# Order of the GpSimd set-up memsets at the start of the fused cross-attention and FFN kernel

A Trainium2 kernel in raw Bass, reviewed for correctness before it was run.

## The reference

~~~python
import numpy as np
import jax
import jax.numpy as jnp
def _softmax(x, axis=-1):
    return jax.nn.softmax(x, axis=axis)
def _gelu(x):
    return jax.nn.gelu(x, approximate=True)
def _silu(x):
    return jax.nn.silu(x)
def _sigmoid(x):
    return jax.nn.sigmoid(x)
def _layernorm(x, axis=-1, eps=1e-05):
    m = jnp.mean(x, axis=axis, keepdims=True)
    v = jnp.var(x, axis=axis, keepdims=True)
    return (x - m) / jnp.sqrt(v + eps)
def _scatter_add(tgt, idx, src, axis=0):
    return tgt.at[idx].add(src)
def _segment_sum(src, seg, n):
    return jax.ops.segment_sum(src, seg, n)
kernel_name = 'mk_xattn_ffn_d1_seqx_r8_0ba293'
def setup_inputs(seed: int=0):
    np.random.seed(seed)
    _w = jnp.asarray
    def _rec_inputs():
        import jax
        import jax.numpy as jnp
        _rk = jax.random.key(seed)
        x = -0.000125 + 0.9999 * jax.random.normal(jax.random.fold_in(_rk, 1), (32, 64, 512), jnp.float32)
        _lenS = 64 - jax.random.randint(jax.random.fold_in(_rk, 7), (32,), 0, max(1, 64 // 4) + 1, jnp.int32)
        _lenS2 = 64 - jax.random.randint(jax.random.fold_in(_rk, 8), (32,), 0, max(1, 64 // 4) + 1, jnp.int32)
        _ctx_4096P = jax.random.normal(jax.random.fold_in(_rk, 11), (32, 16, 512), jnp.float32)
        _ctx_4096c = jax.random.dirichlet(jax.random.fold_in(_rk, 511), 0.3 * jnp.ones((16,), jnp.float32), (32, 64))
        _ctx_4096t = jnp.einsum('bsk,bkd->bsd', _ctx_4096c, _ctx_4096P)
        _ctx_4096t = _ctx_4096t * jax.lax.rsqrt(jnp.mean(jnp.square(_ctx_4096t)) + 1e-12) * 0.953939
        ctx_4096 = -1.52775e-05 + 0.999936 * (_ctx_4096t + 0.3 * jax.random.normal(jax.random.fold_in(_rk, 611), (32, 64, 512), jnp.float32))
        return (x, ctx_4096)
    x, ctx_4096 = _rec_inputs()
    def _L0_xattn_setup():
        import jax, jax.numpy as jnp
        import numpy as np
        NUM_HEADS = 8
        def _proj(W, b, x):
            return jnp.einsum('oi,bil->bol', W, x) + b[:, None]
        key = jax.random.key(seed)
        ks = jax.random.split(key, 11)
        B, D, L = (16, 64, 512)
        s = 1.0 / np.sqrt(D).astype(np.float32)
        return {'x_query': jax.random.normal(ks[0], (B, D, L), jnp.float32), 'x_key': jax.random.normal(ks[1], (B, D, L), jnp.float32), 'x_value': jax.random.normal(ks[2], (B, D, L), jnp.float32), 'Wq': jax.random.normal(ks[3], (D, D), jnp.float32) * s, 'bq': jax.random.normal(ks[4], (D,), jnp.float32) * 0.01, 'Wk': jax.random.normal(ks[5], (D, D), jnp.float32) * s, 'bk': jax.random.normal(ks[6], (D,), jnp.float32) * 0.01, 'Wv': jax.random.normal(ks[7], (D, D), jnp.float32) * s, 'bv': jax.random.normal(ks[8], (D,), jnp.float32) * 0.01, 'Wo': jax.random.normal(ks[9], (D, D), jnp.float32) * s, 'bo': jax.random.normal(ks[10], (D,), jnp.float32) * 0.01}
    _L0_xattn_all = _L0_xattn_setup()
    _L0_xattn_in = {k: v for k, v in _L0_xattn_all.items() if k in ('Wq', 'bq', 'Wk', 'bk', 'Wv', 'bv', 'Wo', 'bo')}
    del _L0_xattn_all
    def _L0_ffn_setup():
        import jax, jax.numpy as jnp
        import numpy as np
        GROUP_SIZE = 128
        def dequantize(imatrix, scales, zeros, group_size, out_dtype):
            rs = jnp.repeat(scales, group_size, axis=0)
            rz = jnp.repeat(zeros, group_size, axis=0)
            return ((imatrix.astype(rs.dtype) - rz.astype(rs.dtype)) * rs).astype(out_dtype)
        key = jax.random.key(seed)
        ks = jax.random.split(key, 10)
        H, I, G = (512, 1792, GROUP_SIZE)
        B, S = (4, 256)
        x = jax.random.normal(ks[0], (B, S, H), dtype=jnp.float32)
        gate_w = jax.random.randint(ks[1], (H, I), 0, 16, dtype=jnp.int32)
        gate_z = jax.random.randint(ks[2], (H // G, I), 0, 16, dtype=jnp.int32)
        gate_s = jax.random.uniform(ks[3], (H // G, I), dtype=jnp.float32) * 0.01
        up_w = jax.random.randint(ks[4], (H, I), 0, 16, dtype=jnp.int32)
        up_z = jax.random.randint(ks[5], (H // G, I), 0, 16, dtype=jnp.int32)
        up_s = jax.random.uniform(ks[6], (H // G, I), dtype=jnp.float32) * 0.01
        down_w = jax.random.randint(ks[7], (I, H), 0, 16, dtype=jnp.int32)
        down_z = jax.random.randint(ks[8], (I // G, H), 0, 16, dtype=jnp.int32)
        down_s = jax.random.uniform(ks[9], (I // G, H), dtype=jnp.float32) * 0.01
        return {'x': x, 'gate_w': gate_w, 'gate_z': gate_z, 'gate_s': gate_s, 'up_w': up_w, 'up_z': up_z, 'up_s': up_s, 'down_w': down_w, 'down_z': down_z, 'down_s': down_s}
    _L0_ffn_all = _L0_ffn_setup()
    _L0_ffn_in = {k: v for k, v in _L0_ffn_all.items() if k in ('gate_w', 'gate_z', 'gate_s', 'up_w', 'up_z', 'up_s', 'down_w', 'down_z', 'down_s')}
    del _L0_ffn_all
    return {'x': x, 'ctx_4096': ctx_4096, 'L0_xattn_Wq': _L0_xattn_in['Wq'], 'L0_xattn_bq': _L0_xattn_in['bq'], 'L0_xattn_Wk': _L0_xattn_in['Wk'], 'L0_xattn_bk': _L0_xattn_in['bk'], 'L0_xattn_Wv': _L0_xattn_in['Wv'], 'L0_xattn_bv': _L0_xattn_in['bv'], 'L0_xattn_Wo': _L0_xattn_in['Wo'], 'L0_xattn_bo': _L0_xattn_in['bo'], 'L0_ffn_gate_w': _L0_ffn_in['gate_w'], 'L0_ffn_gate_z': _L0_ffn_in['gate_z'], 'L0_ffn_gate_s': _L0_ffn_in['gate_s'], 'L0_ffn_up_w': _L0_ffn_in['up_w'], 'L0_ffn_up_z': _L0_ffn_in['up_z'], 'L0_ffn_up_s': _L0_ffn_in['up_s'], 'L0_ffn_down_w': _L0_ffn_in['down_w'], 'L0_ffn_down_z': _L0_ffn_in['down_z'], 'L0_ffn_down_s': _L0_ffn_in['down_s']}
def reference(x, ctx_4096, L0_xattn_Wq, L0_xattn_bq, L0_xattn_Wk, L0_xattn_bk, L0_xattn_Wv, L0_xattn_bv, L0_xattn_Wo, L0_xattn_bo, L0_ffn_gate_w, L0_ffn_gate_z, L0_ffn_gate_s, L0_ffn_up_w, L0_ffn_up_z, L0_ffn_up_s, L0_ffn_down_w, L0_ffn_down_z, L0_ffn_down_s):
    import jax
    import jax.numpy as jnp
    def _L0_xattn_ref(x_query, x_key, x_value, Wq, bq, Wk, bk, Wv, bv, Wo, bo):
        import jax, jax.numpy as jnp
        import numpy as np
        NUM_HEADS = 8
        def _proj(W, b, x):
            return jnp.einsum('oi,bil->bol', W, x) + b[:, None]
        B, D, L = x_query.shape
        h = NUM_HEADS
        Lh = L // h
        q = _proj(Wq, bq, x_query)
        k = _proj(Wk, bk, x_key)
        v = _proj(Wv, bv, x_value)
        qh = q.reshape(B, D, h, Lh).transpose(2, 0, 1, 3)
        kh = k.reshape(B, D, h, Lh).transpose(2, 0, 1, 3)
        vh = v.reshape(B, D, h, Lh).transpose(2, 0, 1, 3)
        scale = 1.0 / jnp.sqrt(jnp.asarray(Lh, x_query.dtype))
        scores = jnp.einsum('hbdk,hbek->hbde', qh, kh) * scale
        p = jax.nn.softmax(scores, axis=-1)
        xh = jnp.einsum('hbde,hbek->hbdk', p, vh)
        x = xh.transpose(1, 2, 0, 3).reshape(B, D, L)
        return _proj(Wo, bo, x)
    def _L0_ffn_ref(x, gate_w, gate_z, gate_s, up_w, up_z, up_s, down_w, down_z, down_s):
        import jax, jax.numpy as jnp
        import numpy as np
        GROUP_SIZE = 128
        def dequantize(imatrix, scales, zeros, group_size, out_dtype):
            rs = jnp.repeat(scales, group_size, axis=0)
            rz = jnp.repeat(zeros, group_size, axis=0)
            return ((imatrix.astype(rs.dtype) - rz.astype(rs.dtype)) * rs).astype(out_dtype)
        dt = x.dtype
        gate_proj = dequantize(gate_w, gate_s, gate_z, GROUP_SIZE, dt)
        up_proj = dequantize(up_w, up_s, up_z, GROUP_SIZE, dt)
        down_proj = dequantize(down_w, down_s, down_z, GROUP_SIZE, dt)
        gate = jax.nn.silu(jnp.dot(x, gate_proj))
        up = jnp.dot(x, up_proj)
        return jnp.dot(gate * up, down_proj)
    x = x + _L0_xattn_ref(_layernorm(x, axis=-1), ctx_4096, ctx_4096, L0_xattn_Wq, L0_xattn_bq, L0_xattn_Wk, L0_xattn_bk, L0_xattn_Wv, L0_xattn_bv, L0_xattn_Wo, L0_xattn_bo)
    x = x + _L0_ffn_ref(_layernorm(x, axis=-1), L0_ffn_gate_w, L0_ffn_gate_z, L0_ffn_gate_s, L0_ffn_up_w, L0_ffn_up_z, L0_ffn_up_s, L0_ffn_down_w, L0_ffn_down_z, L0_ffn_down_s)
    return x
_drawn_inputs = setup_inputs
def setup_inputs(seed=0):
    import zlib
    import numpy as np
    out = dict(_drawn_inputs(seed))
    spreads = {}
    factors = {'L0_xattn_bq': 22.105, 'L0_xattn_bk': 8.0, 'L0_xattn_bv': 8.0, 'L0_xattn_bo': 6.107}
    for name, (base, spread) in spreads.items():
        noise = np.random.default_rng([zlib.crc32(name.encode()), seed]).standard_normal(out[name].shape)
        drawn = base * np.exp(spread * noise) if base else spread * noise
        out[name] = jnp.asarray(drawn.astype(out[name].dtype))
    for name, factor in factors.items():
        out[name] = (out[name] * factor).astype(out[name].dtype)
    return out
~~~

## The kernel before

This version passed the check below.

Parts that the change does not touch are left out, as marked.

~~~python
from contextlib import ExitStack
import concourse.bass as bass
from concourse import mybir
F32 = mybir.dt.float32
F32R = mybir.dt.float32r
I32 = mybir.dt.int32
ALU = mybir.AluOpType
ACT = mybir.ActivationFunctionType
AX_X = mybir.AxisListType.X
P = 128
EPS = 1e-5
def xattn_ffn(nc, x, ctx, Wq, bq, Wk, bk, Wv, bv, Wo, bo,
              gate_w, gate_z, gate_s, up_w, up_z, up_s, down_w, down_z, down_s, out):
    B, D, L = x.shape
    Lh = 64
    NC = L // P
    NT = B * D // P
    I = gate_w.shape[1]
    NG = L // P
    NI = I // P
    CT = 4
    NCH = NT // CT
    CR = CT * P
    NS = NCH * NI
    SCALE = 1.0 / Lh ** 0.5
    assert 2 * D == P and L == 512 and CT == NC == NG and NI % 2 == 0 and down_w.shape == (I, L)
    PRE = CT
# ... lines 28 to 32 left out
    LATE = 11
    PLACES = 4 * NS + LATE
    PER = 4 * NI
# ... lines 36 to 82 left out
    NB = NI // 2
    add_after = {1: 5, 5: 6, 6: 7, 12: 8, 14: 9, 20: 10, 22: 11, 28: 12, 30: 13}
    sub_after = {q: divmod(k, 2) for k, q in enumerate((0, 10, 11, 15, 20, 25, 26, 30, 36, 41, 42, 48, 53, 55))}
    with ExitStack() as keep:
        def sem(name):
            return keep.enter_context(nc.semaphore(name))
        def sb(name, shape, dt=F32, stack=keep):
            return stack.enter_context(nc.sbuf_tensor(name, shape, dt))
# ... lines 91 to 101 left out
        with ExitStack() as s3:
            ctx_pre = sb("ctx_pre", [P, PRE, L], F32, s3)
        hr = sb("hr", [P, 2, 2, CR], F32R)
        with ExitStack() as s4:
            sg = sb("sg", [P, 2, NG, NI], F32, s4)
            ab = sb("ab", [P, 2, NG, NI], F32, s4)
            sp_ = sb("sp_", [P, 2, NG, NI], F32, s4)
            fl = sb("fl", [P, 2, NI], F32, s4)
            big = sb("big", [P, 2, 2, NI], F32, s4)
        t_sb = sb("t_sb", [P, 2, CR])
        u_sb = sb("u_sb", [P, CR])
        ctx_sb = sb("ctx_sb", [P, 2, L])
        xn = sb("xn", [P, 2, L])
        xn2 = sb("xn2", [P, 2, L])
        wraw = xn2[0:D, 0, 0:4 * D].rearrange("o (m i) -> o m i", m=4)
        s_raw = xn2[:, 1, 0:2 * P].rearrange("r (a p) -> r a p", a=2)
        b_row = xn2[:, 1, 2 * P:2 * P + 4 * D].rearrange("a (m o) -> a m o", m=4)
        b_hi, b_two, pick_r = (xT[:, 1, 0, 0, i * P:(i + 1) * P] for i in range(3))
        pick, ones = (xn2[:, 0, i * P:(i + 1) * P] for i in (2, 3))
        qkT = sb("qkT", [P, 2, 2 * NC * D])
        v_sb = sb("v_sb", [P, 2, 2, 4 * Lh])
        e_sb = sb("e_sb", [P, 2, 2, NC, D])
        aT = sb("aT", [P, 2, 4 * D])
        ident = sb("ident", [P, P])
        wT = sb("wT", [P, 4, D])
        warm = sb("warm", [P, 1])
        bqk = sb("bqk", [P, 2, D])
        bvo = sb("bvo", [P, 2])
        ratio = sb("ratio", [P, 2, NG - 1, NI])
        half_g = sb("half_g", [P, NI])
        last_u = sb("last_u", [P, NI])
        sd = sb("sd", [P, NI, NC])
        st6 = sb("st6", [P, 2, 6])
        mv = sb("mv", [P, 2, NT, 2])
        ve = sb("ve", [P, 2, NT])
        rs = sb("rs", [P, 2, NT])
        nm = sb("nm", [P, 2, NT])
        power = sb("power", [P, 1])
        mx = sb("mx", [P, 2 * NC])
        sm = sb("sm", [P, 2 * NC])
        ri = sb("ri", [P, 2 * NC])
        z_out = nc.dram_tensor("z_out", [2, NG * I], F32)
        banks = keep.enter_context(nc.psum_tensor("banks", [P, 8, 512], F32))
        G_BANK, U_BANK, RING_BANK = (0, 2), (1, 3), 4
        s_wsm, s_wsm2, s_bias, s_bvo, s_sc, s_id, s_warm, s_row = (
            sem(n) for n in ("s_wsm", "s_wsm2", "s_bias", "s_bvo", "s_sc", "s_id", "s_warm", "s_row"))
        s_x = [sem(f"s_xin{t}") for t in range(NT)]
        s_ctxp = [sem(f"s_ctxp{t}") for t in range(PRE)]
        s_ctx = [sem(f"s_ctx{i}") for i in range(2)]
        s_wgu = [sem(f"s_wgu{k}") for k in range(2 * NB)]
        s_zgu = [sem(f"s_zgu{k}") for k in range(2 * NB)]
        s_wd = [sem(f"s_wd{i}") for i in range(NB)]
        s_zd = [sem(f"s_zd{i}") for i in range(2)]
        s_zraw, s_zneg, s_zout, s_dif = sem("s_zraw"), sem("s_zneg"), sem("s_zout"), sem("s_dif")
        s_tr, s_tr2, s_trs, s_wT, s_prep, s_scl, s_low, s_inv, s_brow, s_bqk = (
            sem(n) for n in ("s_tr", "s_tr2", "s_trs", "s_wT", "s_prep", "s_scl", "s_low", "s_inv", "s_brow", "s_bqk"))
        s_st = [sem(f"s_st{m}") for m in range(2)]
        s_ag = [sem(f"s_ag{m}") for m in range(2)]
        s_ve = [sem(f"s_ve{m}") for m in range(2)]
        s_rs = [sem(f"s_rs{m}") for m in range(2)]
        s_nm = [sem(f"s_nm{m}") for m in range(2)]
        s_xn, s_xnp, s_xn2, s_xn2p, s_pr = (sem(n) for n in ("s_xn", "s_xnp", "s_xn2", "s_xn2p", "s_pr"))
        s_bQK, s_bS, s_bV, s_bM, s_bA = (sem(n) for n in ("s_bQK", "s_bS", "s_bV", "s_bM", "s_bA"))
        s_qk, s_qka, s_two, s_mx, s_sub, s_exp, s_sum, s_ri, s_p = (
            sem(n) for n in ("s_qk", "s_qka", "s_two", "s_mx", "s_sub", "s_exp", "s_sum", "s_ri", "s_p"))
        s_v, s_aT, s_x1 = sem("s_v"), sem("s_aT"), sem("s_x1")
        s_full, s_free, s_xhi = sem("s_full"), sem("s_free"), sem("s_xhi")
        s_G = [sem(f"s_G{i}") for i in range(2)]
        s_U = [sem(f"s_U{i}") for i in range(2)]
        s_Gs = [sem(f"s_Gs{i}") for i in range(2)]
        s_Us = [sem(f"s_Us{i}") for i in range(2)]
        s_tanh, s_gt, s_uf, s_h, s_hi, s_lo = (
            sem(n) for n in ("s_tanh", "s_gt", "s_uf", "s_h", "s_hi", "s_lo"))
        s_lastn, s_lastX, s_lasthi, s_lastlo = (sem(n) for n in ("s_lastn", "s_lastX", "s_lasthi", "s_lastlo"))
        s_out = sem("s_out")
        def tiles(a):
            return a.rearrange("b d l -> (b d) l").rearrange("(t p) l -> p t l", p=P)
        xf, cf, of = tiles(x), tiles(ctx), tiles(out)
        def ctx_of(t):
            return ctx_pre[:, t, :] if t < PRE else ctx_sb[:, t % 2, :]
        def wait_ctx(eng, t):
            if t < PRE:
                eng.wait_ge(s_ctxp[t], 16)
            else:
                eng.wait_ge(s_ctx[t % 2], 16 * ((t - PRE) // 2 + 1))
        def wait_qk(eng, t):
            eng.wait_ge(s_qk, t + 1 if t <= PRE else PRE + 1 + 2 * (t - PRE))
            eng.wait_ge(s_qka, min(t, PRE) + 1)
        def pair(kind, t):
            if kind == "QK":
                return 0 if t < PRE else 2 if t == PRE else 6
            return 2 if t < PRE and kind == "S" else 6
        def blocks(bank):
            return banks[:, bank, :].rearrange("p (c r) -> p c r", c=NC)
        def unit_bank(u):
            if slot[u] < PRE:
                return RING_BANK
            return RING_BANK + slot[u] % (2 if slot[u] < wide else 4)
        def freed_for(u):
            s = slot[u]
            if s < PRE:
                return s
            return s - 1 if s < wide else min(s - 1, wide) if s < wide + 4 else s - 3
        def gu_piece(k):
            i, m = divmod(k, 2)
            return wgu[:, m, :, 2 * i * P:(2 * i + 2) * P]
        def flat(a):
            return a[:, :, :, :].rearrange("p m g t -> p (m g t)")
        block = keep.enter_context(nc.Block())
        @block.sync
        def _(sync):
            def load_x(t):
                sync.dma_start(x_sb[:, t, :], xf[:, t, :]).then_inc(s_x[t], 16)
            def load_ctx(t):
                if t < PRE:
                    sync.dma_start(ctx_pre[:, t, :], cf[:, t, :]).then_inc(s_ctxp[t], 16)
                    return
                if t >= PRE + 2:
                    sync.wait_ge(s_bV, t - 1)
                sync.dma_start(ctx_sb[:, t % 2, :], cf[:, t, :]).then_inc(s_ctx[t % 2], 16)
            def load_zeros(k):
                i, m = divmod(k, 2)
                z = z_out[m].rearrange("(g n) -> g n", g=NG)[:, 2 * i * P:(2 * i + 2) * P]
                sync.dma_start(gu_piece(k).bitcast(F32), z.partition_broadcast(P)).then_inc(s_zgu[k], 16)
            def load_down(i):
                b = slice(2 * i, 2 * i + 2)
                sync.dma_start(wd_in[:, b, :], down_w[2 * i * P:(2 * i + 2) * P, :].rearrange(
                    "(g p) n -> p g n", p=P)).then_inc(s_wd[i], 16)
                if i >= 2:
                    sync.wait_ge(s_dif, 2 * (i - 1))
                sync.dma_start(z_d[:, i % 2, :, :], down_z[b, :].partition_broadcast(P)).then_inc(s_zd[i % 2], 16)
            sync.dma_start(wraw[:, 1, :], Wk).then_inc(s_wsm, 16)
            for t in range(2):
                load_x(t)
                load_ctx(t)
            load_x(2)
            load_x(3)
            sync.dma_start(s_raw[0:NG * NI, 0, :], gate_s.rearrange("g (t p) -> (g t) p", p=P)).then_inc(s_sc, 16)
            sync.dma_start(s_raw[NG * NI:2 * NG * NI, 0, :],
                           up_s.rearrange("g (t p) -> (g t) p", p=P)).then_inc(s_sc, 16)
            sync.dma_start(s_raw[0:NI * NC, 1, :], down_s.rearrange("g (t p) -> (g t) p", p=P)).then_inc(s_sc, 16)
            load_ctx(2)
            load_ctx(3)
            sync.wait_ge(s_zneg, 1)
            sync.dma_start(z_out[:, :].rearrange("m (p n) -> p m n", n=64), z_neg).then_inc(s_zout, 16)
            sync.wait_ge(s_zout, 16)
            load_zeros(0)
            load_zeros(1)
            load_x(4)
            sync.wait_ge(s_zgu[1], 16)
            load_zeros(2)
            sync.wait_ge(s_wgu[0], 16)
            load_zeros(3)
            load_ctx(4)
            sync.wait_ge(s_wgu[1], 16)
            load_zeros(4)
            load_x(5)
            sync.wait_ge(s_wgu[2], 16)
            load_zeros(5)
            load_down(0)
            load_ctx(5)
            load_zeros(6)
            sync.wait_ge(s_wgu[3], 16)
            load_x(6)
            load_zeros(7)
            load_ctx(6)
            load_down(1)
            load_zeros(8)
            load_zeros(9)
            load_x(7)
            load_down(2)
            load_ctx(7)
            load_zeros(10)
            load_zeros(11)
            load_down(3)
            load_x(8)
            load_zeros(12)
            load_zeros(13)
            load_down(4)
            load_ctx(8)
            load_x(9)
            load_down(5)
            load_ctx(9)
            load_x(10)
            load_down(6)
            for t in range(11, NT):
                load_x(t)
            for c in range(1, NCH):
                for t in range(CT * c + 6, min(CT * c + 10, NT)):
                    load_ctx(t)
                for t in range(CT * (c - 1), CT * c):
                    sync.wait_ge(s_free, slot["Y", t] + 1)
                    sync.dma_start(of[:, t, :], x_sb[:, t, :]).then_inc(s_out, 16)
            for b in range(NC):
                sync.wait_ge(s_free, slot["YB", b] + 1)
                cols = slice(b * P, (b + 1) * P)
                sync.dma_start(of[:, NT - CT:, cols], x_sb[:, NT - CT:, cols]).then_inc(s_out, 16)
            sync.wait_ge(s_out, 16 * NT)
        @block.gpsimd
        def _(pool):
            pool.memset(xn2[:, 1, 2 * P:], 0.0).then_inc(s_row, 1)
            pool.memset(ident[:, :], 0.0).then_inc(s_id, 1)
            pool.wait_ge(s_id, 1)
            pool.affine_select(out=ident[:, :], in_=ident[:, :], compare_op=ALU.not_equal, fill=1.0,
                               base=0, pattern=[[-1, P]], channel_multiplier=1).then_inc(s_id, 1)
            pool.memset(power[:, :], -0.5).then_inc(s_id, 1)
            pool.memset(xn2[:, 0, 2 * P:], 0.0).then_inc(s_id, 1)
            for m, v in enumerate((bv, bo)):
                pool.dma_start(b_row[0:1, 2 + m, :], v.rearrange("(a o) -> a o", a=1)).then_inc(s_bvo, 16)
            pool.wait_ge(s_id, 4)
            pool.memset(pick[0:2], 1.0).then_inc(s_id, 1)
            pool.memset(ones[0:1], 1.0).then_inc(s_id, 1)
            pool.wait_ge(s_id, 6)
            pool.tensor_copy(pick_r, pick).then_inc(s_two, 1)
            def rstd(m, t):
                pool.wait_ge(s_ve[m], t + 1)
                pool.tensor_tensor(rs[:, m, t:t + 1], ve[:, m, t:t + 1], power[:, :], ALU.pow).then_inc(s_rs[m], 1)
            def weigh(t):
                pool.wait_ge(s_ri, t + 1)
                e = e_sb[:, t % 2, :, :, :].rearrange("p h c e -> p (h c) e")
                pool.tensor_tensor(e, e, ri[:, :].unsqueeze(2).to_broadcast([P, 2 * NC, D]), ALU.mult).then_inc(s_p, 1)
            def norm1(t):
                pool.wait_ge(s_nm[0], t + 1)
                pool.wait_ge(s_bQK, t - 1)
                pool.tensor_scalar(xn[:, t % 2, :], x_sb[:, t, :], rs[:, 0, t:t + 1], nm[:, 0, t:t + 1],
                                   ALU.mult, ALU.add).then_inc(s_xnp, 1)
            def norm2(t):
                pool.wait_ge(s_nm[1], t + 1)
                pool.wait_ge(s_full, slot["X", t - 2] + 1)
                pool.tensor_scalar(xn2[:, t % 2, :], x_sb[:, t, :], rs[:, 1, t:t + 1], nm[:, 1, t:t + 1],
                                   ALU.mult, ALU.add).then_inc(s_xn2p, 1)
            def add_weights(k):
                i, m = divmod(k, 2)
                pool.wait_ge(s_zgu[k], 16)
                pool.dma_start(gu_piece(k), (gate_w, up_w)[m][:, 2 * i * P:(2 * i + 2) * P].rearrange(
                    "(g p) n -> p g n", p=P), accum_op=ALU.add).then_inc(s_wgu[k], 16)
            def product(n):
                h = t_sb[:, n % 2, :]
                pool.wait_ge(s_gt, n + 1)
                pool.wait_ge(s_uf, n + 1)
                pool.tensor_tensor(h, h, u_sb[:, :], ALU.mult).then_inc(s_h, 1)
            def high(n):
                pool.wait_ge(s_h, n + 1)
                if n >= 2:
                    pool.wait_ge(s_full, slot["D", n - 2, NC - 1] + 1)
                else:
                    pool.wait_ge(s_bV, PRE)
                pool.tensor_copy(hr[:, n % 2, 0, :], t_sb[:, n % 2, :]).then_inc(s_hi, 1)
            def low(n):
                pool.wait_ge(s_hi, n + 1)
                pool.tensor_tensor(hr[:, n % 2, 1, :], t_sb[:, n % 2, :], hr[:, n % 2, 0, :].bitcast(F32),
                                   ALU.subtract).then_inc(s_lo, 1)
            def two_rows():
                b = b_row[:, 0:2, :]
                hi, two = (a.rearrange("a (m o) -> a m o", m=2) for a in (b_hi, b_two))
                pool.wait_ge(s_bias, 32)
                pool.tensor_copy(hi, b).then_inc(s_two, 1)
                pool.wait_ge(s_two, 2)
                pool.tensor_tensor(two, b, hi.bitcast(F32), ALU.subtract).then_inc(s_two, 1)
                pool.wait_ge(s_two, 3)
                pool.tensor_copy(two[0:1], hi[0:1].bitcast(F32)).then_inc(s_two, 1)
            def prepare():
                pool.wait_ge(s_scl, 2)
                pool.tensor_scalar(flat(ab), flat(sg), 0.0, None, ALU.max).then_inc(s_pr, 1)
                pool.tensor_scalar(flat(sp_), flat(sg), 0.0, None, ALU.min).then_inc(s_pr, 1)
                pool.wait_ge(s_pr, 2)
                pool.tensor_tensor(flat(ab), flat(ab), flat(sp_), ALU.subtract).then_inc(s_pr, 1)
                pool.wait_ge(s_pr, 3)
                pool.tensor_tensor(big[:, :, 0:2, :], ab[:, :, 0:2, :], ab[:, :, 2:4, :], ALU.add).then_inc(s_pr, 1)
                pool.wait_ge(s_pr, 4)
                pool.tensor_tensor(fl[:, :, :], big[:, :, 0, :], big[:, :, 1, :], ALU.add).then_inc(s_pr, 1)
                pool.wait_ge(s_pr, 5)
                pool.tensor_scalar(fl[:, :, :], fl[:, :, :], 2.0 ** -32, 1e-37, ALU.mult, ALU.max).then_inc(s_pr, 1)
                pool.wait_ge(s_pr, 6)
                floor = fl[:, :, :].unsqueeze(2).to_broadcast([P, 2, NG, NI])
                pool.tensor_tensor(ab[:, :, :, :], ab[:, :, :, :], floor, ALU.subtract).then_inc(s_pr, 1)
                pool.wait_ge(s_pr, 7)
                pool.tensor_scalar(flat(ab), flat(ab), 0.0, 2.0, ALU.is_lt, ALU.mult).then_inc(s_pr, 1)
                pool.wait_ge(s_pr, 8)
                pool.tensor_tensor(ab[:, :, :, :], ab[:, :, :, :], floor, ALU.mult).then_inc(s_pr, 1)
                pool.wait_ge(s_pr, 9)
                pool.tensor_tensor(flat(sp_), flat(sg), flat(ab), ALU.add).then_inc(s_pr, 1)
            def ratios():
                pool.wait_ge(s_inv, 1)
                pool.tensor_tensor(ratio[:, :, :, :], sp_[:, :, 0:NG - 1, :], ab[:, :, 1:NG, :], ALU.mult).then_inc(s_low, 1)
                pool.tensor_scalar(half_g[:, :], sp_[:, 0, NG - 1, :], 0.5, None, ALU.mult).then_inc(s_low, 1)
                pool.wait_ge(s_low, 2)
                pool.tensor_tensor(last_u[:, :], half_g[:, :], sp_[:, 1, NG - 1, :], ALU.mult).then_inc(s_prep, 1)
            rstd(0, 0)
            two_rows()
            for t in range(1, PRE):
                rstd(0, t)
            weigh(0)
            add_weights(0)
            weigh(1)
            rstd(1, 0)
            add_weights(1)
            prepare()
            weigh(2)
            rstd(1, 1)
            add_weights(2)
            weigh(3)
            rstd(1, 2)
            rstd(0, 4)
            ratios()
            add_weights(3)
            rstd(1, 3)
            add_weights(4)
            for q in range(PLACES):
                at = step_at(q)
                if q in norm1_at[1]:
                    rstd(0, norm1_at[1][q])
                if q in norm2_at[1]:
                    rstd(1, norm2_at[1][q])
                if q in norm2_at[3]:
                    norm2(norm2_at[3][q])
                if q in norm1_at[3]:
                    norm1(norm1_at[3][q])
                if q - 4 in sv_after:
                    weigh(sv_after[q - 4])
                if at and at[1] == NG - 1:
                    product(at[0])
                    if at[0] < NS - 1:
                        high(at[0])
                    low(at[0])
                if q in add_after:
                    add_weights(add_after[q])
        @block.scalar
        def _(act):
            def load(s, dst, src):
                act.dma_start(dst, src).then_inc(s, 16)
            act.wait_ge(s_warm, 1)
            act.activation(warm[:, 0:1], warm[:, 0:1], ACT.Exp)
            load(s_wsm, wraw[:, 0, :], Wq)
            act.wait_ge(s_row, 1)
            for m, v in enumerate((bq, bk)):
                load(s_bias, b_row[0:2, m, :], v.partition_broadcast(2))
            load(s_wsm2, wraw[:, 2, :], Wv)
            load(s_wsm2, wraw[:, 3, :], Wo)
            for m, z in enumerate((gate_z, up_z)):
                load(s_zraw, z_raw[:, m, :].bitcast(I32), z.rearrange("g (a n) -> (g a) n", n=64))
            def normalise(dst, m, t):
                act.wait_ge(s_nm[m], t + 1)
                return act.activation(dst, x_sb[:, t, :], ACT.Identity, bias=nm[:, m, t:t + 1],
                                      scale=rs[:, m, t:t + 1])
            def norm1(t):
                if t >= 2:
                    act.wait_ge(s_bQK, t - 1)
                normalise(xn[:, t % 2, :], 0, t).then_inc(s_xn, 1)
            def norm2(t):
                if t < 2:
                    act.wait_ge(s_tr2, 1)
                    act.wait_ge(s_trs, 1)
                else:
                    act.wait_ge(s_full, slot["X", t - 2] + 1)
                normalise(xn2[:, t % 2, :], 1, t).then_inc(s_xn2, 1)
            def take_v(t):
                act.wait_ge(s_bV, t + 1)
                if t >= PRE:
                    act.wait_ge(s_bS, t + 1)
                if t >= 2:
                    act.wait_ge(s_bA, t - 1)
                act.activation(v_sb[:, t % 2, :, :], banks[:, 6:8, 256:512], ACT.Identity,
                               bias=bvo[:, 0:1]).then_inc(s_v, 1)
            def power_of(t):
                act.wait_ge(s_sub, t + 1)
                act.activation(e_sb[:, t % 2, :, :, :], e_sb[:, t % 2, :, :, :], ACT.Exp, scale=SCALE).then_inc(s_exp, 1)
            def take_a(t):
                act.wait_ge(s_bM, t + 1)
                if t >= 1:
                    act.wait_ge(s_bA, t)
                if t >= PRE:
                    act.wait_ge(s_x1, t)
                act.copy(aT[:, :, :], banks[:, 6:8, 0:256]).then_inc(s_aT, 1)
            def take_x(t):
                act.wait_ge(s_full, slot["X", t] + 1)
                c = t // CT
                if c >= 2:
                    act.wait_ge(s_U[1], 2 * NI * (c - 1))
                cols = slice(t % CT * P, (t % CT + 1) * P)
                act.copy(xT[:, c % 2, 0, :, cols], blocks(unit_bank(("X", t)))).then_inc(s_xhi, 1)
            def rescale(n, g):
                it = n % NI
                for bank, full, done, m in ((G_BANK[n % 2], s_G, s_Gs, 0), (U_BANK[n % 2], s_U, s_Us, 1)):
                    act.wait_ge(full[n % 2], NG * (n // 2) + g + 1)
                    act.activation(banks[:, bank, :], banks[:, bank, :], ACT.Copy,
                                   scale=ratio[:, m, g, it:it + 1]).then_inc(done[n % 2], 1)
            def gate(n):
                it = n % NI
                act.wait_ge(s_G[n % 2], NG * (n // 2 + 1))
                if n >= 2:
                    act.wait_ge(s_lo, n - 1)
                act.activation(t_sb[:, n % 2, :], banks[:, G_BANK[n % 2], :], ACT.Tanh,
                               scale=half_g[:, it:it + 1]).then_inc(s_tanh, 1)
            def take_u(n):
                it = n % NI
                act.wait_ge(s_U[n % 2], NG * (n // 2 + 1))
                if n >= 1:
                    act.wait_ge(s_h, n)
                act.activation(u_sb[:, :], banks[:, U_BANK[n % 2], :], ACT.Copy,
                               scale=last_u[:, it:it + 1]).then_inc(s_uf, 1)
            def high(n):
# ... lines 504 to 577 left out
        def _(pe):
            HALVES = [slice(i * D, (i + 1) * D) for i in range(2)]
            TURNS = [(0, 0), (0, 1), (1, 0), (1, 1)]
# ... lines 581 to 644 left out
            def turn_x(t):
# ... lines 646 to 650 left out
                for g in range(NG):
                    mm = pe.transpose(bank[:, g * P:(g + 1) * P], xn2[:, t % 2, g * P:(g + 1) * P], ident[:, :])
                mm.then_inc(s_full, 1)
            def turn_y(t):
# ... lines 655 to 657 left out
                for b in range(NC):
                    mm = pe.transpose(bank[:, b * P:(b + 1) * P], yT[c % 2][:, b, i * P:(i + 1) * P], ident[:, :])
                mm.then_inc(s_full, 1)
            def turn_last(b):
                bank = free_slot(("YB", b))
                pe.wait_ge(s_free, slot["D", NS - 1, b] + 1)
                for i in range(CT):
                    mm = pe.transpose(bank[:, i * P:(i + 1) * P], yT[(NCH - 1) % 2][:, b, i * P:(i + 1) * P],
                                      ident[:, :])
                mm.then_inc(s_full, 1)
            def gate_up(n, g):
# ... lines 669 to 713 left out
            def stir(n, bank=RING_BANK + 1):
                while n > 0:
                    k = min(n, NC)
                    pe.matmul(blocks(bank)[:, 0:k, :], ident[:, :], ident[:, :].unsqueeze(1).to_broadcast([P, k, P]),
                              start=True, stop=True)
                    n -= k
            pe.wait_ge(s_id, 2)
            stir(6)
            pe.wait_ge(s_wsm, 32)
            for m in range(2):
                for r in HALVES:
                    mm = pe.matmul(banks[r, 4, m * D:(m + 1) * D], wraw[:, m, :], ident[0:D, 0:D], start=True, stop=True)
            mm.then_inc(s_tr, 1)
            pe.wait_ge(s_id, 6)
            pe.wait_ge(s_bias, 32)
            pe.matmul(banks[:, 7, 0:2 * D], ones, b_row[:, 0:2, :], start=True, stop=True).then_inc(s_brow, 1)
# ... lines 730 to 734 left out
            for m in range(2, 4):
                for r in HALVES:
                    mm = pe.matmul(banks[r, 7, m * D:(m + 1) * D], wraw[:, m, :], ident[0:D, 0:D], start=True, stop=True)
            pe.wait_ge(s_bvo, 32)
            for m in range(2):
# ... lines 740 to 747 left out
            ng, nd = 2 * NG * NI, NI * NC
            pe.transpose(banks[:, 4, 0:ng], s_raw[0:ng, 0, :], ident[0:ng, 0:ng])
            pe.transpose(banks[:, 4, ng:ng + nd], s_raw[0:nd, 1, :], ident[0:nd, 0:nd]).then_inc(s_trs, 1)
            stir(2)
            stir(1)
# ... lines 753 to 801 left out
            for h, (n, done) in enumerate(((s_lastn, s_lastX), (s_xn2, s_full))):
                pe.wait_ge(n, (1, PRE)[h])
                for g in range(2 * h, 2 * h + 2):
                    mm = pe.transpose(banks[:, RING_BANK + h, g * P:(g + 1) * P],
                                      xn2[:, (PRE - 1) % 2, g * P:(g + 1) * P], ident[:, :])
                mm.then_inc(done, 1)
            stir(3, U_BANK[0])
# ... lines 809 to 1028 left out
_INS = ["x", "ctx_4096", "L0_xattn_Wq", "L0_xattn_bq", "L0_xattn_Wk", "L0_xattn_bk", "L0_xattn_Wv", "L0_xattn_bv",
        "L0_xattn_Wo", "L0_xattn_bo", "L0_ffn_gate_w", "L0_ffn_gate_z", "L0_ffn_gate_s", "L0_ffn_up_w",
        "L0_ffn_up_z", "L0_ffn_up_s", "L0_ffn_down_w", "L0_ffn_down_z", "L0_ffn_down_s"]
def kernel(**inputs):
# ... lines 1033 to 1037 left out
    for name in _INS:
        a = np.ascontiguousarray(inputs[name])
        arrays[f"in_{name}"] = a
        args.append(nc.dram_tensor(f"in_{name}", a.shape, mybir.dt.from_np(a.dtype), kind="ExternalInput").ap())
    out = nc.dram_tensor("out", arrays["in_x"].shape, F32, kind="ExternalOutput").ap()
# ... lines 1043 to 1045 left out
~~~

## The change

The GpSimd prologue clears the identity buffer first and the bias-row scratch second. The identity is the head of a chain: clear, `affine_select`, then the warm-up and weight transposes on TensorE that wait for `s_id`. Starting that chain one memset earlier lets TensorE begin sooner. The bias-row scratch keeps its own semaphore `s_row` for the loads that ScalarE issues.

~~~diff
--- before.py
+++ after.py
@@ -298,10 +298,10 @@
                 sync.dma_start(of[:, NT - CT:, cols], x_sb[:, NT - CT:, cols]).then_inc(s_out, 16)
             sync.wait_ge(s_out, 16 * NT)
         @block.gpsimd
         def _(pool):
+            pool.memset(ident[:, :], 0.0).then_inc(s_id, 1)
             pool.memset(xn2[:, 1, 2 * P:], 0.0).then_inc(s_row, 1)
-            pool.memset(ident[:, :], 0.0).then_inc(s_id, 1)
             pool.wait_ge(s_id, 1)
             pool.affine_select(out=ident[:, :], in_=ident[:, :], compare_op=ALU.not_equal, fill=1.0,
                                base=0, pattern=[[-1, P]], channel_multiplier=1).then_inc(s_id, 1)
             pool.memset(power[:, :], -0.5).then_inc(s_id, 1)
~~~

## The check

The check is the build for the chip, then a run in the instruction-level simulator with its race detector on. The run must end, and the outputs must be finite and agree with the reference within bounds. The ways it can end:

A. it passes
B. a data race: two accesses to the same memory (SBUF, PSUM or DRAM) that nothing orders, a PSUM bank conflict among them
C. a semaphore race: a wait that different increments can meet, or an increment or clear that is not ordered with a wait and can change what the wait sees
D. deadlock or hang: instructions wait on each other for ever, whether the build finds the cycle, the simulator stops, or the run times out
E. NaN or inf turns up in an output or on the way
F. wrong values: finite, but they differ from the reference by more than the check allows
G. a read of memory that was never written or still holds another tile's data, or an access out of bounds
H. the build refuses the kernel: no space, an operand or instruction that the hardware rules do not allow, or a check of the builder such as low-precision accumulation
I. the chip stops the program with an error

## The review, before the run

The change swaps two memsets on one queue. Values and total increments stay the same, so the question is which waits relied on the old order.

**Semaphore counts.** `s_id` still gets 1 from the `ident` memset, 2 from `affine_select`, 3 from `power`, 4 from `xn2[:, 0, 2 * P:]`, and 5 and 6 from `pick` and `ones`. `s_row` still gets one increment. No wait can starve, no cycle appears, and no semaphore gains a second producer.

**`ident`.** `pool.wait_ge(s_id, 1)` still stands between its memset and `affine_select`. TensorE waits with `pe.wait_ge(s_id, 2)` before `stir(6)`. Safe.

**`pick` and `ones`.** They lie in `xn2[:, 0, 2P:4P]`. `pool.wait_ge(s_id, 4)` follows the memset of that range, and `s_id` 6 precedes the copy. Safe.

**`b_row` columns 0 and 1 (bq, bk).** `b_row` is `xn2[:, 1, 2P:2P+4D]`, which is floats 256 to 511 of slot 1. That is exactly the range of the moved memset. ScalarE runs `act.wait_ge(s_row, 1)` before its two loads, so these stay ordered. `two_rows` and the TensorE matmul wait for `s_bias` 32, which comes after `s_row`. TensorE also waits for `s_id` 6, and those later Pool increments still follow the moved memset. Safe.

**`wraw` and `s_raw`.** `wraw` is floats 0 to 255 of slot 0. `s_raw` is floats 0 to 255 of slot 1. Neither overlaps the moved memset.

**`b_row` columns 2 and 3 (bv, bo).** This is the least trusted place. GpSimd issues `pool.dma_start(b_row[0:1, 2 + m, :], v.rearrange(...))` itself. The destination is partition 0, floats 384 to 511 of slot 1, all inside `xn2[:, 1, 2 * P:]`. The memset and the DMA both write these bytes, so the memset must finish first.

The only wait on the Pool queue before these DMAs is `pool.wait_ge(s_id, 1)`. There is no `s_row` wait, and `pool.wait_ge(s_id, 4)` comes after the DMAs.

- Before the change, the scratch memset was first and the `ident` memset second. `s_id` reaching 1 meant that the second instruction of an in-order engine had completed, so the first had too. That wait covered the scratch memset without naming it.
- After the change, `s_id` reaches 1 when the `ident` memset completes, with the scratch memset behind it. The wait says nothing about the scratch memset. Its increment goes to `s_row`, which only ScalarE is seen to wait for.

`affine_select`, the `power` memset and the slot 0 memset lie in between, but none of them is waited for before the DMA.

Program order alone is not a completion fence here. The Trainium skill's GPSIMD Engine Reference says that an instruction's completion gates whatever waits on its semaphore and does not hold back the next Pool instruction. The kernel follows that rule elsewhere: it waits for `s_id` 4 before `pool.memset(pick[0:2], 1.0)` overwrites bytes that Pool cleared earlier. A DMA write, carried out by other engines, needs the same protection.

**Values.** In simulated time the memset is probably done well before the DMA bytes land, so bv and bo should come out right. Wrong numbers or NaN are unlikely to be the first symptom. The race detector would report a write-after-write overlap on `xn2`.

**What could save it.** If the detector counts a GpSimd-issued DMA as ordered behind all earlier Pool instructions, the version passes. No line in the code shown relies on that.

**Elsewhere.** No shape, dtype, bank or slot changed, so build refusal and out-of-bounds access are remote.

Chances: A 17%, B 77%, C 2%, D 1%, E 0.5%, F 1%, G 1%, H 0.3%, I 0.2%.

Forecast: B.

## The result

The version failed with a data race.

~~~text
RaceCondition: Single-core race (core 0)
WRITE(xn2) without proper synchronization with prior op WRITE(xn2) which is Pool instruction #6, but this WRITE is only synchronized with Pool instructions through #5. The current op is SDMA packets on SWDGE queue 0 (qPoolDynamic) engines 0,1,2,3,4,5,6,7,8,9,10,11,12,13,14,15 (#0 on engine 0).
Prior Instruction I-175 :  PL Memset out=[dt.float32@xn2_set+768:[[1024, 128], [1, 256]]] mode=Const constant=0  update:S[s_row]++1
Current Instruction I-182 :  PL DMACopy out=[dt.float32@xn2_set+896:[[1024, 1], [4, 16], [1, 4]]] in=[dt.float32@in_L0_xattn_bv_set:[[4, 16], [1, 1], [1, 4]]] queue=qPoolDynamic mode=Copy oob_is_err=True cce_op=AluOpType.bypass single_packet=False ant_dge_precooked=False  update:S[s_bvo]+=16
~~~

## The repair

A later version passed the same check. Against the failing version:

~~~diff
--- before.py
+++ after.py
@@ -294,19 +294,19 @@
                     sync.dma_start(of[:, t, :], x_sb[:, t, :]).then_inc(s_out, 16)
             for b in range(NC):
                 sync.wait_ge(s_free, slot["YB", b] + 1)
                 cols = slice(b * P, (b + 1) * P)
                 sync.dma_start(of[:, NT - CT:, cols], x_sb[:, NT - CT:, cols]).then_inc(s_out, 16)
             sync.wait_ge(s_out, 16 * NT)
         @block.gpsimd
         def _(pool):
             pool.memset(ident[:, :], 0.0).then_inc(s_id, 1)
-            pool.memset(xn2[:, 1, 2 * P:], 0.0).then_inc(s_row, 1)
+            pool.memset(xn2[:, 1, 2 * P:3 * P], 0.0).then_inc(s_row, 1)
             pool.wait_ge(s_id, 1)
             pool.affine_select(out=ident[:, :], in_=ident[:, :], compare_op=ALU.not_equal, fill=1.0,
                                base=0, pattern=[[-1, P]], channel_multiplier=1).then_inc(s_id, 1)
             pool.memset(power[:, :], -0.5).then_inc(s_id, 1)
             pool.memset(xn2[:, 0, 2 * P:], 0.0).then_inc(s_id, 1)
             for m, v in enumerate((bv, bo)):
                 pool.dma_start(b_row[0:1, 2 + m, :], v.rearrange("(a o) -> a o", a=1)).then_inc(s_bvo, 16)
             pool.wait_ge(s_id, 4)
             pool.memset(pick[0:2], 1.0).then_inc(s_id, 1)
~~~

## Why

**The bytes.** `xn2` is `[P, 2, L]` with `L == 512`, so one partition holds 1024 floats and slot 1 begins at float 512. `pool.memset(xn2[:, 1, 2 * P:], 0.0)` starts at 512 + 256 = 768 and covers 256 floats on 128 partitions. That is the tool's `xn2_set+768:[[1024, 128], [1, 256]]`.

`b_row` begins at that same float 768 and holds four rows of D = 64. Row 2 (bv) starts at 768 + 2·64 = 896, which is the tool's `xn2_set+896`. Row 3 (bo) starts at 960. Both lie inside the memset's range, on partition 0, so the memset and each of the two DMAs write the same bytes.

**What ordered them before.** The scratch memset came first in the Pool block, then the `ident` memset with `.then_inc(s_id, 1)`, then `pool.wait_ge(s_id, 1)`. The increment came from the later memset, so the wait covered the earlier one too. The bias DMAs were issued after that wait.

**What the change did.** The `ident` memset now comes first and the scratch memset second. `pool.wait_ge(s_id, 1)` is met by the `ident` memset alone. The scratch memset increments `s_row`, and in the printed code only ScalarE waits for that, before its bq and bk loads.

No other wait stands on the Pool queue before `pool.dma_start(b_row[0:1, 2 + m, :], ...)`. The wait for `s_id` 4 comes after the DMAs.

**The message.** It names the scratch memset as Pool instruction #6 and says that the DMA is synchronized only through #5. That fits the code: the `ident` memset directly precedes the scratch memset and is the last instruction that the wait covers. The reported DMA reads `in_L0_xattn_bv_set`. The bo DMA has the same overlap with no further wait; the run stopped at the first report.

**The repair.** One line changes: the memset becomes `xn2[:, 1, 2 * P:3 * P]`. It now covers floats 768 to 895, which are `b_row` rows 0 and 1 only. In the printed set-up code the bv and bo rows, 896 to 1023, are now written by their DMAs alone; `norm2` reuses the slot later. The race is cured by making the writes disjoint, with no new wait, and the `ident`-first order stays. The remaining overlap, with the bq and bk loads, is still ordered by `act.wait_ge(s_row, 1)`.

**Why the smaller clear is enough.** Rows 0 and 1 need written, finite values on every partition. Their loads fill only partitions 0 and 1, while `pe.matmul(banks[:, 7, 0:2 * D], ones, b_row[:, 0:2, :], ...)` and `two_rows` use all 128. The shrunk memset still supplies zeros for partitions 2 to 127.

Rows 2 and 3 are loaded on partition 0 only. Partitions 1 to 127 of those rows lose their zeros. The printed code has no reader of them before `norm2` overwrites the slot, but most of the lines after `pe.wait_ge(s_bvo, 32)` that use these rows are left out. Since unwritten memory is NaN in the simulator and the repaired version passed, the evidence points to readers that do not need those zeros.

**Not settled.** Adding `pool.wait_ge(s_row, 1)` before the two DMAs would restore the order with the wide memset kept (not run). No run shows what bv and bo would have held if the racing version had been carried to its end.

## On a chip

Nothing shown measures it on a chip. If the memset's zeros landed after the DMA, bv or bo would be zeroed and the output would be silently wrong; the Trainium skill's GPSIMD Engine Reference says that completion gates only what waits on the instruction's semaphore and does not hold back the next Pool instruction. In practice the memset has a long lead, with three Pool instructions and the roughly 1 µs first-byte latency of a Pool-issued DMA between, so harm looks unlikely, though no wait excludes it.

## The review in hindsight

The forecast was right, and so were the cause and the pair of instructions. The deciding step was to ask which writers share the moved memset's bytes and then which wait on the issuing queue covers it: "`s_id` reaching 1 meant that the second instruction of an in-order engine had completed, so the first had too." The review set that against the new order, where "The wait says nothing about the scratch memset."

It also checked that `pool.wait_ge(s_id, 4)` comes too late, and separated the bq and bk loads, which `s_row` protects, from the bv and bo DMAs, which nothing protects. The one doubt it left open was whether the detector treats a Pool-issued DMA as ordered behind all earlier Pool instructions. The message answers that: it does not.

There is no real flaw. Its expectation that the values would come out right was neither confirmed nor refuted, because the run stopped at the race.

## What to carry to other kernels

When two instructions on one queue are swapped, look for waits that covered both through the later one's semaphore; after the swap such a wait no longer covers the instruction that moved behind the one that increments it. List every writer and reader of the bytes of the instruction that moved later, and find for each a wait that now reaches it. A DMA issued from a compute engine's queue is not ordered behind that engine's earlier writes by program order: it needs a wait on them or an explicit drain, or bytes that they do not touch.
